# A change to a kernel

A Trainium2 kernel in Tile for eight cores. Each change is traced through the code before it is run; then its result is given, and at the end why.

## The inputs

From the reference program:

~~~python
kernel_name = 'mk_xattn_ffn_d1_seqx_r4_7722c1'
~~~

The reference program's inputs, by name, type and shape, before any split over the cores:

~~~text
x: bfloat16 [32, 128, 256]
ctx_512: bfloat16 [32, 128, 128]
L0_xattn_Wq: bfloat16 [256, 256]
L0_xattn_bq: bfloat16 [256]
L0_xattn_Wk: bfloat16 [128, 256]
L0_xattn_bk: bfloat16 [256]
L0_xattn_Wv: bfloat16 [128, 256]
L0_xattn_bv: bfloat16 [256]
L0_xattn_Wo: bfloat16 [256, 256]
L0_xattn_bo: bfloat16 [256]
L0_ffn_router_w: bfloat16 [256, 8]
L0_ffn_router_b: bfloat16 [8]
L0_ffn_routed_w1: bfloat16 [8, 256, 128]
L0_ffn_routed_w3: bfloat16 [8, 256, 128]
L0_ffn_routed_w2: bfloat16 [8, 128, 256]
L0_ffn_shared_w1: bfloat16 [2, 256, 128]
L0_ffn_shared_w3: bfloat16 [2, 256, 128]
L0_ffn_shared_w2: bfloat16 [2, 128, 256]
~~~

## The kernel

This version passes the check below.

~~~python
import concourse.bass as bass
import concourse.tile as tile
from concourse import mybir
from concourse.libnrt import PhysicalAddress, get_dma_mask_from_physical, logical_to_physical_core_id
from concourse.masks import make_identity
NCORE = 8
F32 = mybir.dt.float32
BF = mybir.dt.bfloat16
FP = mybir.dt.float16
U32 = mybir.dt.uint32
ACT = mybir.ActivationFunctionType
ALU = mybir.AluOpType
AX = mybir.AxisListType
NH = 16
DK = 16
EPS = 1e-5
def input_shard_spec():
    rows = (("core_a", "core_b", "hbm"), None, None)
    return {"x": rows, "ctx_512": rows}
def kernel(tc: tile.TileContext, ins: dict, outs: list) -> None:
    nc = tc.nc
    out = outs[0]
    x_d, ctx_d = ins["x"], ins["ctx_512"]
    V, S, G, T = nc.vector, nc.scalar, nc.gpsimd, nc.tensor
    with (
        tc.sbuf_pool(name="const", bufs=1) as cp,
        tc.sbuf_pool(name="work", bufs=1) as wk,
        tc.sbuf_pool(name="ring", bufs=4) as rg,
        tc.tile_pool(name="ps_s", bufs=4, space=bass.MemoryType.PSUM) as ps_s,
        tc.tile_pool(name="ps_w", bufs=2, space=bass.MemoryType.PSUM) as ps_w,
        tc.tile_pool(name="ps_a", bufs=1, space=bass.MemoryType.PSUM) as ps_a,
    ):
        xs = cp.tile([128, 4, 256], BF, name="xs")
        cs = cp.tile([128, 4, 128], BF, name="cs")
        wq = cp.tile([128, 2, 256], BF, name="wq")
        wk_ = cp.tile([128, 256], BF, name="wk_")
        wv = cp.tile([128, 256], BF, name="wv")
        wo = cp.tile([128, 2, 256], BF, name="wo")
        rw = cp.tile([128, 2, 8], BF, name="rw")
        w1 = cp.tile([128, 10, 2, 128], BF, name="w1")
        w3 = cp.tile([128, 10, 2, 128], BF, name="w3")
        w2 = cp.tile([128, 10, 256], BF, name="w2")
        bz = cp.tile([128, 1032], BF, name="bz")
        land = cp.tile([128, 2, NCORE, 2, 256], BF, name="land")
        xr = x_d.rearrange("b p d -> p b d")
        nc.sync.dma_start(out=xs[:, 0:2, :], in_=xr[:, 0:2, :])
        nc.scalar.dma_start(out=cs[:], in_=ctx_d.rearrange("b p d -> p b d"))
        nc.sync.dma_start(out=xs[:, 2:4, :], in_=xr[:, 2:4, :])
        nc.scalar.dma_start(out=wk_[:], in_=ins["L0_xattn_Wk"][:, :])
        nc.sync.dma_start(out=wq[:], in_=ins["L0_xattn_Wq"].rearrange("(p k) n -> p k n", k=2))
        nc.sync.dma_start(out=wv[:], in_=ins["L0_xattn_Wv"][:, :])
        G.memset(bz[:], 0.0)
        for i, n in enumerate(("bq", "bk", "bv", "bo")):
            nc.gpsimd.dma_start(out=bz[0:1, i * 256:(i + 1) * 256], in_=ins["L0_xattn_" + n][:].unsqueeze(0))
        nc.gpsimd.dma_start(out=bz[0:1, 1024:1032], in_=ins["L0_ffn_router_b"][:].unsqueeze(0))
        nc.sync.dma_start(out=wo[:], in_=ins["L0_xattn_Wo"].rearrange("(p k) n -> p k n", k=2))
        nc.sync.dma_start(out=rw[:], in_=ins["L0_ffn_router_w"].rearrange("(p k) e -> p k e", k=2))
        nc.sync.dma_start(out=w1[:, 8:10], in_=ins["L0_ffn_shared_w1"].rearrange("e (p k) h -> p e k h", k=2))
        nc.sync.dma_start(out=w3[:, 8:10], in_=ins["L0_ffn_shared_w3"].rearrange("e (p k) h -> p e k h", k=2))
        nc.sync.dma_start(out=w2[:, 8:10], in_=ins["L0_ffn_shared_w2"].rearrange("e p d -> p e d"))
        nc.sync.dma_start(out=w1[:, 0:8], in_=ins["L0_ffn_routed_w1"].rearrange("e (p k) h -> p e k h", k=2))
        nc.sync.dma_start(out=w3[:, 0:8], in_=ins["L0_ffn_routed_w3"].rearrange("e (p k) h -> p e k h", k=2))
        nc.sync.dma_start(out=w2[:, 0:8], in_=ins["L0_ffn_routed_w2"].rearrange("e p d -> p e d"))
        idb = cp.tile([128, 128], BF, name="idb")
        idf = cp.tile([128, 128], FP, name="idf")
        ones = cp.tile([128, 256], BF, name="ones")
        vaug = cp.tile([128, 4, NH, DK + 1], FP, name="vaug")
        mhalf = cp.tile([128, 4], F32, name="mhalf")
        iot = cp.tile([128, 8], F32, name="iot")
        par = cp.tile([128, 2], F32, name="par")
        pi = cp.tile([128, 1], mybir.dt.int32, name="pi")
        pj = cp.tile([128, 1], mybir.dt.int32, name="pj")
        make_identity(nc, idb[:])
        V.tensor_copy(idf[:], idb[:])
        V.memset(ones[:], 1.0)
        V.memset(vaug[:], 1.0)
        V.memset(mhalf[:], -0.5)
        G.iota(iot[:], pattern=[[1, 8]], base=0, channel_multiplier=0, allow_small_or_imprecise_dtypes=True)
        G.iota(pi[:], pattern=[[1, 1]], base=0, channel_multiplier=1)
        V.tensor_scalar(pj[:], pi[:], 4, 1, op0=ALU.logical_shift_right, op1=ALU.bitwise_and)
        V.tensor_copy(par[:, 1:2], pj[:])
        V.tensor_scalar(par[:, 0:1], par[:, 1:2], -1.0, 1.0, op0=ALU.mult, op1=ALU.add)
        def rstd(mv, n, tag):
            ve = wk.tile([128, n], F32, name="ve" + tag)
            rs = wk.tile([128, n], F32, name="rs" + tag)
            G.tensor_scalar(ve[:], mv[:, :, 1], EPS, None, op0=ALU.add)
            G.tensor_tensor(rs[:], ve[:], mhalf[:, 0:n], op=ALU.pow)
            return rs
        ctT = wk.tile([128, 4, 128], BF, name="ctT")
        pt = ps_w.tile([128, 4, 128], BF, name="pt", tag="w")
        for b in range(4):
            T.transpose(pt[:, b, :], cs[:, b, :], idb[:])
        V.tensor_copy(ctT[:], pt[:])
        ke = [wk.tile([128, 2, 512], FP, name="ke%d" % p) for p in range(2)]
        ctTf = ctT[:].rearrange("p b t -> p (b t)")
        for m in range(2):
            pk = ps_s.tile([128, 512], F32, name="pk", tag="s")
            T.matmul(pk[:], lhsT=wk_[:, m * 128:(m + 1) * 128], rhs=ctTf, start=True, stop=False)
            for hh in range(2):
                T.matmul(pk[:, hh * 256:(hh + 1) * 256], lhsT=bz[:, 256 + m * 128:256 + (m + 1) * 128], rhs=ones[:], start=False, stop=hh == 1)
            V.tensor_scalar(ke[0][:, m, :], pk[:], par[:, 0:1], None, op0=ALU.mult)
            S.mul(ke[1][:, m, :], pk[:], par[:, 1:2])
        for h in range(2):
            pv = ps_s.tile([128, 2, 256], F32, name="pv", tag="s")
            for j in range(2):
                b = 2 * h + j
                T.matmul(pv[:, j, :], lhsT=ctT[:, b, :], rhs=wv[:], start=True, stop=False)
                T.matmul(pv[:, j, :], lhsT=ones[:, 0:128], rhs=bz[:, 512:768], start=False, stop=True)
            S.copy(vaug[:, 2 * h:2 * h + 2, :, 0:DK], pv[:].rearrange("p b (h d) -> p b h d", d=DK))
        xn2T = wk.tile([128, 2, 512], FP, name="xn2T")
        gb = wk.tile([128, 8, 512], FP, name="gb")
        accs = []
        def attention(h):
            mv = wk.tile([128, 2, 2], F32, name="mv%d" % h)
            for j in range(2):
                st = rg.tile([128, 6], F32, name="st")
                V.bn_stats(st[:], xs[:, 2 * h + j, :])
                V.bn_aggr(mv[:, j, :], st[:])
            rs = rstd(mv, 2, "a%d" % h)
            xn = rg.tile([128, 2, 256], FP, name="xn")
            for j in range(2):
                V.tensor_scalar(xn[:, j, :], xs[:, 2 * h + j, :], mv[:, j, 0:1], rs[:, j:j + 1], op0=ALU.subtract, op1=ALU.mult)
            px = ps_w.tile([128, 2, 256], FP, name="px", tag="w")
            for k in range(2):
                for j in range(2):
                    T.transpose(px[:, k, j * 128:(j + 1) * 128], xn[:, j, k::2], idf[:])
            xT = rg.tile([128, 2, 256], FP, name="xT")
            V.tensor_copy(xT[:], px[:])
            pq = ps_w.tile([128, 2, 256], F32, name="pq", tag="w")
            for m in range(2):
                T.matmul(pq[:, m, :], lhsT=bz[:, m * 128:(m + 1) * 128], rhs=ones[:], start=True, stop=False)
                for k in range(2):
                    T.matmul(pq[:, m, :], lhsT=wq[:, k, m * 128:(m + 1) * 128], rhs=xT[:, k, :], start=False, stop=k == 1)
            qT = rg.tile([128, 2, 256], FP, name="qT")
            V.tensor_copy(qT[:], pq[:])
            acc = ps_a.tile([128, 2, 256], F32, name="acc%d" % h)
            accs.append(acc)
            mv2 = wk.tile([128, 2, 2], F32, name="mw%d" % h)
            T.matmul(acc[:], lhsT=idb[:], rhs=xs[:, 2 * h:2 * h + 2, :], start=True, stop=False, skip_group_check=True)
            for j in range(2):
                b = 2 * h + j
                ets = []
                pss = [ps_s.tile([128, 2, 2, 128], F32, name="psc", tag="s") for _ in range(4)]
                for m in range(2):
                    for p in range(2):
                        for g in range(4):
                            r = slice(32 * g, 32 * g + 32)
                            T.matmul(pss[g][:, m, p, :], lhsT=ke[p][r, m, b * 128:(b + 1) * 128], rhs=qT[r, m, j * 128:(j + 1) * 128], start=True, stop=True, skip_group_check=True)
                for g in range(4):
                    et = rg.tile([128, 2, 2, 128], BF, name="et", bufs=8)
                    S.activation(et[:], pss[g][:], ACT.Exp, scale=0.25)
                    ets.append(et)
                po = ps_w.tile([128, NH, DK + 1], F32, name="po", tag="w")
                for g in range(4):
                    for m in range(2):
                        for p in range(2):
                            hd = m * 8 + 2 * g + p
                            T.matmul(po[:, hd, :], lhsT=ets[g][:, m, p, :], rhs=vaug[:, b, hd, :], start=True, stop=True, skip_group_check=True)
                rz = rg.tile([128, NH], F32, name="rz")
                V.reciprocal(rz[:], po[:, :, DK])
                on = rg.tile([128, NH, DK], FP, name="on")
                V.tensor_tensor(on[:], po[:, :, 0:DK], rz[:].unsqueeze(2).to_broadcast([128, NH, DK]), op=ALU.mult)
                onf = on[:].rearrange("p h d -> p (h d)")
                pot = ps_w.tile([128, 2, 128], FP, name="pot", tag="w")
                for k in range(2):
                    T.transpose(pot[:, k, :], onf[:, k::2], idf[:])
                oT = rg.tile([128, 2, 128], FP, name="oT")
                V.tensor_copy(oT[:], pot[:])
                a = acc[:, j, :]
                T.matmul(a, lhsT=ones[:, 0:128], rhs=bz[:, 768:1024], start=False, stop=False, skip_group_check=True)
                for k in range(2):
                    T.matmul(a, lhsT=oT[:, k, :], rhs=wo[:, k, :], start=False, stop=k == 1, skip_group_check=True)
                st = rg.tile([128, 6], F32, name="st")
                V.bn_stats(st[:], a)
                V.bn_aggr(mv2[:, j, :], st[:])
            rs2 = rstd(mv2, 2, "b%d" % h)
            xn2 = rg.tile([128, 2, 256], FP, name="xn2")
            for j in range(2):
                V.tensor_scalar(xn2[:, j, :], acc[:, j, :], mv2[:, j, 0:1], rs2[:, j:j + 1], op0=ALU.subtract, op1=ALU.mult)
            px2 = ps_w.tile([128, 2, 256], FP, name="px2", tag="w")
            for k in range(2):
                for j in range(2):
                    T.transpose(px2[:, k, j * 128:(j + 1) * 128], xn2[:, j, k::2], idf[:])
            V.tensor_copy(xn2T[:, :, h * 256:(h + 1) * 256], px2[:])
        def router(h):
            pl = ps_w.tile([128, 2, 8], F32, name="pl", tag="w")
            for j in range(2):
                T.matmul(pl[:, j, :], lhsT=ones[:, 0:128], rhs=bz[:, 1024:1032], start=True, stop=False, skip_group_check=True)
                for k in range(2):
                    T.matmul(pl[:, j, :], lhsT=xn2T[:, k, h * 256 + j * 128:h * 256 + (j + 1) * 128], rhs=rw[:, k, :], start=False, stop=k == 1, skip_group_check=True)
            lg = rg.tile([128, 2, 8], F32, name="lg")
            V.tensor_copy(lg[:], pl[:])
            mx = rg.tile([128, 2, 8], F32, name="mx")
            ix = rg.tile([128, 2, 8], U32, name="ix")
            for j in range(2):
                V.max(out=mx[:, j, :], in_=lg[:, j, :])
                V.max_index(ix[:, j, :], mx[:, j, :], lg[:, j, :])
            ixf = rg.tile([128, 2, 2], F32, name="ixf")
            V.tensor_copy(ixf[:], ix[:, :, 0:2])
            d = rg.tile([128, 2, 1], F32, name="d")
            V.tensor_tensor(d[:], mx[:, :, 0:1], mx[:, :, 1:2], op=ALU.subtract)
            th = rg.tile([128, 2, 1], F32, name="th")
            S.activation(th[:], d[:], ACT.Tanh, scale=0.5)
            gt = rg.tile([128, 2, 2], F32, name="gt")
            V.tensor_scalar(gt[:, :, 0:1], th[:], 0.5, 0.5, op0=ALU.mult, op1=ALU.add)
            V.tensor_scalar(gt[:, :, 1:2], th[:], -0.5, 0.5, op0=ALU.mult, op1=ALU.add)
            oh = rg.tile([128, 2, 2, 8], F32, name="oh")
            iob = iot[:].unsqueeze(1).to_broadcast([128, 2, 8])
            gts = rg.tile([128, 2, 8], FP, name="gts")
            for i in range(2):
                V.tensor_tensor(oh[:, i], iob, ixf[:, :, i:i + 1].to_broadcast([128, 2, 8]), op=ALU.is_equal)
                V.tensor_tensor(oh[:, i], oh[:, i], gt[:, :, i:i + 1].to_broadcast([128, 2, 8]), op=ALU.mult)
            V.tensor_tensor(gts[:], oh[:, 0], oh[:, 1], op=ALU.add)
            for e in range(0, 8, 2):
                pg = ps_w.tile([128, 2, 256], F32, name="pg", tag="w")
                for i in range(2):
                    for j in range(2):
                        T.matmul(pg[:, i, j * 128:(j + 1) * 128], lhsT=gts[:, j, e + i:e + i + 1].to_broadcast([128, 128]), rhs=idf[:], start=True, stop=True, skip_group_check=True)
                S.copy(gb[:, e:e + 2, h * 256:(h + 1) * 256], pg[:])
        res = cp.tile([128, 4, 256], BF, name="res")
        def ffn(h):
            acc = accs[h]
            hs = slice(h * 256, (h + 1) * 256)
            order = [8, 9, 0, 1, 2, 3, 4, 5, 6, 7]
            for n, e in enumerate(order):
                p1 = ps_s.tile([128, 256], F32, name="p1", tag="s")
                p3 = ps_s.tile([128, 256], F32, name="p3", tag="s")
                for k in range(2):
                    T.matmul(p1[:], lhsT=w1[:, e, k, :], rhs=xn2T[:, k, hs], start=k == 0, stop=k == 1)
                for k in range(2):
                    T.matmul(p3[:], lhsT=w3[:, e, k, :], rhs=xn2T[:, k, hs], start=k == 0, stop=k == 1)
                s = rg.tile([128, 256], BF, name="s")
                S.activation(s[:], p1[:], ACT.Silu)
                if e < 8:
                    sg = rg.tile([128, 256], BF, name="sg")
                    V.tensor_tensor(sg[:], s[:], gb[:, e, hs], op=ALU.mult)
                    s = sg
                m = rg.tile([128, 256], BF, name="m")
                V.tensor_tensor(m[:], s[:], p3[:], op=ALU.mult)
                for j in range(2):
                    T.matmul(acc[:, j, :], lhsT=m[:, j * 128:(j + 1) * 128], rhs=w2[:, e, :], start=False, stop=n == 9, skip_group_check=True)
            S.copy(res[:, 2 * h, :], acc[:, 0, :])
            V.tensor_copy(res[:, 2 * h + 1, :], acc[:, 1, :])
        outr = out.rearrange("(r b) p d -> p r b d", b=4)
        def send(cc, h):
            recv = cc.sems[h]
            for arm in tc.SwitchCoreId([mybir.EngineType.Pool], n=256):
                rank = arm.logical % NCORE
                root = arm.logical - rank
                me = arm.pa.phys
                if rank == 0:
                    total = 0
                    for r in range(1, NCORE):
                        src = logical_to_physical_core_id(root + r, arm.node_id_4, trn_type="TRN2")
                        total += bin(get_dma_mask_from_physical(src, me)).count("1")
                    if h == 0:
                        cc.wait_entry_barrier(synchronizes=[land[:]])
                    cc.wait_inc(recv, total, acquire=[land[:, h]])
                    nc.gpsimd.dma_start(outr[:, 0, 2 * h:2 * h + 2, :], res[:, 2 * h:2 * h + 2, :])
                    for j in range(2):
                        nc.gpsimd.dma_start(outr[:, 1:, 2 * h + j, :], land[:, h, 1:, j, :])
                else:
                    dst = logical_to_physical_core_id(root, arm.node_id_4, trn_type="TRN2")
                    pa = PhysicalAddress.from_phys(dst, node_id=arm.node_id_4)
                    cc.remote_dma(
                        land[:, h, rank, :, :], res[:, 2 * h:2 * h + 2, :], remote_sem=recv,
                        pid=pa.pnc, routing_id=pa.rid, dma_engine_mask=get_dma_mask_from_physical(me, dst),
                    )
        attention(0)
        router(0)
        attention(1)
        router(1)
        with tc.collective(replica_groups=[list(range(NCORE))], shared_outs=[land[:]], sems=2) as cc:
            ffn(0)
            send(cc, 0)
            ffn(1)
            send(cc, 1)
~~~

## The check

Each version is built for the chip and then run in the instruction-level simulator with its race detector on. The run must end, and the outputs must be finite and agree with the reference within bounds. A version can fail by a data race, a semaphore race, a deadlock, NaN or inf, wrong values, a read of memory that it has not written, or a refusal by the build. The simulator fills memory that was never written with NaN and refuses most reads of bytes that still belong to an earlier tile. Tile gives a tile its slot at its first write; tiles of one tag take their slots in the order in which the code first writes them, while other ready work may be reordered; a deadlock over slots is found when the kernel is built.

## Change 1, to the kernel above

~~~diff
--- before.py
+++ after.py
@@ -8,9 +8,10 @@
 BF = mybir.dt.bfloat16
 FP = mybir.dt.float16
 U32 = mybir.dt.uint32
+I32 = mybir.dt.int32
 ACT = mybir.ActivationFunctionType
 ALU = mybir.AluOpType
-AX = mybir.AxisListType
+ET = mybir.EngineType
 NH = 16
 DK = 16
 EPS = 1e-5
@@ -21,7 +22,7 @@
     nc = tc.nc
     out = outs[0]
     x_d, ctx_d = ins["x"], ins["ctx_512"]
-    V, S, G, T = nc.vector, nc.scalar, nc.gpsimd, nc.tensor
+    V, S, G, T, SP = nc.vector, nc.scalar, nc.gpsimd, nc.tensor, nc.sync
     with (
         tc.sbuf_pool(name="const", bufs=1) as cp,
         tc.sbuf_pool(name="work", bufs=1) as wk,
@@ -33,7 +34,7 @@
         xs = cp.tile([128, 4, 256], BF, name="xs")
         cs = cp.tile([128, 4, 128], BF, name="cs")
         wq = cp.tile([128, 2, 256], BF, name="wq")
-        wk_ = cp.tile([128, 256], BF, name="wk_")
+        wkk = cp.tile([128, 256], BF, name="wkk")
         wv = cp.tile([128, 256], BF, name="wv")
         wo = cp.tile([128, 2, 256], BF, name="wo")
         rw = cp.tile([128, 2, 8], BF, name="rw")
@@ -41,210 +42,329 @@
         w3 = cp.tile([128, 10, 2, 128], BF, name="w3")
         w2 = cp.tile([128, 10, 256], BF, name="w2")
         bz = cp.tile([128, 1032], BF, name="bz")
-        land = cp.tile([128, 2, NCORE, 2, 256], BF, name="land")
-        xr = x_d.rearrange("b p d -> p b d")
-        nc.sync.dma_start(out=xs[:, 0:2, :], in_=xr[:, 0:2, :])
-        nc.scalar.dma_start(out=cs[:], in_=ctx_d.rearrange("b p d -> p b d"))
-        nc.sync.dma_start(out=xs[:, 2:4, :], in_=xr[:, 2:4, :])
-        nc.scalar.dma_start(out=wk_[:], in_=ins["L0_xattn_Wk"][:, :])
-        nc.sync.dma_start(out=wq[:], in_=ins["L0_xattn_Wq"].rearrange("(p k) n -> p k n", k=2))
-        nc.sync.dma_start(out=wv[:], in_=ins["L0_xattn_Wv"][:, :])
-        G.memset(bz[:], 0.0)
-        for i, n in enumerate(("bq", "bk", "bv", "bo")):
-            nc.gpsimd.dma_start(out=bz[0:1, i * 256:(i + 1) * 256], in_=ins["L0_xattn_" + n][:].unsqueeze(0))
-        nc.gpsimd.dma_start(out=bz[0:1, 1024:1032], in_=ins["L0_ffn_router_b"][:].unsqueeze(0))
-        nc.sync.dma_start(out=wo[:], in_=ins["L0_xattn_Wo"].rearrange("(p k) n -> p k n", k=2))
-        nc.sync.dma_start(out=rw[:], in_=ins["L0_ffn_router_w"].rearrange("(p k) e -> p k e", k=2))
-        nc.sync.dma_start(out=w1[:, 8:10], in_=ins["L0_ffn_shared_w1"].rearrange("e (p k) h -> p e k h", k=2))
-        nc.sync.dma_start(out=w3[:, 8:10], in_=ins["L0_ffn_shared_w3"].rearrange("e (p k) h -> p e k h", k=2))
-        nc.sync.dma_start(out=w2[:, 8:10], in_=ins["L0_ffn_shared_w2"].rearrange("e p d -> p e d"))
-        nc.sync.dma_start(out=w1[:, 0:8], in_=ins["L0_ffn_routed_w1"].rearrange("e (p k) h -> p e k h", k=2))
-        nc.sync.dma_start(out=w3[:, 0:8], in_=ins["L0_ffn_routed_w3"].rearrange("e (p k) h -> p e k h", k=2))
-        nc.sync.dma_start(out=w2[:, 0:8], in_=ins["L0_ffn_routed_w2"].rearrange("e p d -> p e d"))
+        lands = [cp.tile([128, NCORE, n, 256], BF, name="land%d" % n) for n in (3, 1)]
+        res = cp.tile([128, 4, 256], BF, name="res")
         idb = cp.tile([128, 128], BF, name="idb")
         idf = cp.tile([128, 128], FP, name="idf")
-        ones = cp.tile([128, 256], BF, name="ones")
+        ones = cp.tile([128, 512], BF, name="ones")
         vaug = cp.tile([128, 4, NH, DK + 1], FP, name="vaug")
         mhalf = cp.tile([128, 4], F32, name="mhalf")
         iot = cp.tile([128, 8], F32, name="iot")
         par = cp.tile([128, 2], F32, name="par")
-        pi = cp.tile([128, 1], mybir.dt.int32, name="pi")
-        pj = cp.tile([128, 1], mybir.dt.int32, name="pj")
-        make_identity(nc, idb[:])
-        V.tensor_copy(idf[:], idb[:])
-        V.memset(ones[:], 1.0)
-        V.memset(vaug[:], 1.0)
-        V.memset(mhalf[:], -0.5)
-        G.iota(iot[:], pattern=[[1, 8]], base=0, channel_multiplier=0, allow_small_or_imprecise_dtypes=True)
-        G.iota(pi[:], pattern=[[1, 1]], base=0, channel_multiplier=1)
-        V.tensor_scalar(pj[:], pi[:], 4, 1, op0=ALU.logical_shift_right, op1=ALU.bitwise_and)
-        V.tensor_copy(par[:, 1:2], pj[:])
-        V.tensor_scalar(par[:, 0:1], par[:, 1:2], -1.0, 1.0, op0=ALU.mult, op1=ALU.add)
-        def rstd(mv, n, tag):
-            ve = wk.tile([128, n], F32, name="ve" + tag)
-            rs = wk.tile([128, n], F32, name="rs" + tag)
-            G.tensor_scalar(ve[:], mv[:, :, 1], EPS, None, op0=ALU.add)
-            G.tensor_tensor(rs[:], ve[:], mhalf[:, 0:n], op=ALU.pow)
-            return rs
+        pi = cp.tile([128, 1], I32, name="pi")
+        pj = cp.tile([128, 1], I32, name="pj")
+        gpad = cp.tile([128, 4, 128], FP, name="gpad")
+        sel = cp.tile([128, 2, 128], FP, name="sel")
+        actd = cp.tile([128, 2], F32, name="actd")
         ctT = wk.tile([128, 4, 128], BF, name="ctT")
-        pt = ps_w.tile([128, 4, 128], BF, name="pt", tag="w")
-        for b in range(4):
-            T.transpose(pt[:, b, :], cs[:, b, :], idb[:])
-        V.tensor_copy(ctT[:], pt[:])
         ke = [wk.tile([128, 2, 512], FP, name="ke%d" % p) for p in range(2)]
-        ctTf = ctT[:].rearrange("p b t -> p (b t)")
-        for m in range(2):
-            pk = ps_s.tile([128, 512], F32, name="pk", tag="s")
-            T.matmul(pk[:], lhsT=wk_[:, m * 128:(m + 1) * 128], rhs=ctTf, start=True, stop=False)
-            for hh in range(2):
-                T.matmul(pk[:, hh * 256:(hh + 1) * 256], lhsT=bz[:, 256 + m * 128:256 + (m + 1) * 128], rhs=ones[:], start=False, stop=hh == 1)
-            V.tensor_scalar(ke[0][:, m, :], pk[:], par[:, 0:1], None, op0=ALU.mult)
-            S.mul(ke[1][:, m, :], pk[:], par[:, 1:2])
-        for h in range(2):
-            pv = ps_s.tile([128, 2, 256], F32, name="pv", tag="s")
-            for j in range(2):
-                b = 2 * h + j
-                T.matmul(pv[:, j, :], lhsT=ctT[:, b, :], rhs=wv[:], start=True, stop=False)
-                T.matmul(pv[:, j, :], lhsT=ones[:, 0:128], rhs=bz[:, 512:768], start=False, stop=True)
-            S.copy(vaug[:, 2 * h:2 * h + 2, :, 0:DK], pv[:].rearrange("p b (h d) -> p b h d", d=DK))
+        qT = wk.tile([128, 4, 2, 128], FP, name="qT")
+        rza = wk.tile([128, 4, NH], F32, name="rza")
         xn2T = wk.tile([128, 2, 512], FP, name="xn2T")
         gb = wk.tile([128, 8, 512], FP, name="gb")
-        accs = []
-        def attention(h):
-            mv = wk.tile([128, 2, 2], F32, name="mv%d" % h)
-            for j in range(2):
+        acc = ps_a.tile([128, 4, 256], F32, name="acc")
+        xr = x_d.rearrange("b p d -> p b d")
+        def wview(n):
+            return ins[n].rearrange("e (p k) h -> p e k h", k=2)
+        with tc.manual_schedule(engines={ET.PE, ET.Activation, ET.DVE, ET.Pool, ET.SP}):
+            SP.dma_start(out=xs[:, 0:2, :], in_=xr[:, 0:2, :])
+            S.dma_start(out=cs[:], in_=ctx_d.rearrange("b p d -> (b p) d").rearrange("(p j) d -> p j d", j=4))
+            V.memset(ones[:], 1.0)
+            make_identity(nc, idb[:])
+            V.memset(bz[:].bitcast(F32), 0.0)
+            S.dma_start(out=wkk[:], in_=ins["L0_xattn_Wk"][:, :])
+            SP.dma_start(out=wq[:], in_=ins["L0_xattn_Wq"].rearrange("(p k) n -> p k n", k=2))
+            def bias(eng, i, n, w=256):
+                eng.dma_start(out=bz[0:1, i * 256:i * 256 + w], in_=ins[n][:].unsqueeze(0))
+            bias(S, 1, "L0_xattn_bk")
+            bias(S, 0, "L0_xattn_bq")
+            SP.dma_start(out=wv[:], in_=ins["L0_xattn_Wv"][:, :])
+            bias(SP, 2, "L0_xattn_bv")
+            SP.dma_start(out=xs[:, 2:4, :], in_=xr[:, 2:4, :])
+            SP.dma_start(out=wo[:], in_=ins["L0_xattn_Wo"].rearrange("(p k) n -> p k n", k=2))
+            bias(SP, 3, "L0_xattn_bo")
+            bias(SP, 4, "L0_ffn_router_b", 8)
+            SP.dma_start(out=rw[:], in_=ins["L0_ffn_router_w"].rearrange("(p k) e -> p k e", k=2))
+            SP.dma_start(out=w1[:, 8:10], in_=wview("L0_ffn_shared_w1"))
+            SP.dma_start(out=w3[:, 8:10], in_=wview("L0_ffn_shared_w3"))
+            SP.dma_start(out=w2[:, 8:10], in_=ins["L0_ffn_shared_w2"].rearrange("e p d -> p e d"))
+            SP.dma_start(out=w1[:, 0:8], in_=wview("L0_ffn_routed_w1"))
+            SP.dma_start(out=w3[:, 0:8], in_=wview("L0_ffn_routed_w3"))
+            SP.dma_start(out=w2[:, 0:8], in_=ins["L0_ffn_routed_w2"].rearrange("e p d -> p e d"))
+            wm = ps_w.tile([128, 512], F32, name="wm", tag="w")
+            for _ in range(7):
+                T.matmul(wm[:], lhsT=ones[:, 0:128], rhs=ones[:], start=True, stop=True)
+            S.activation(actd[:], wm[:, 0:2], ACT.Exp, scale=0.0)
+            V.memset(mhalf[:], -0.5)
+            V.memset(vaug[:, :, :, DK:DK + 1], 1.0)
+            V.memset(gpad[:].bitcast(F32), 0.0)
+            G.iota(pi[:], pattern=[[1, 1]], base=0, channel_multiplier=1)
+            V.tensor_scalar(pj[:], pi[:], 4, 1, op0=ALU.logical_shift_right, op1=ALU.bitwise_and)
+            V.tensor_copy(par[:, 1:2], pj[:])
+            V.tensor_scalar(par[:, 0:1], par[:, 1:2], -1.0, 1.0, op0=ALU.mult, op1=ALU.add)
+            G.iota(iot[:], pattern=[[1, 8]], base=0, channel_multiplier=0, allow_small_or_imprecise_dtypes=True)
+            V.tensor_copy(idf[:], idb[:])
+            def rstd(mv, tag):
+                rs = wk.tile([128, 1], F32, name="rs" + tag)
+                ve = wk.tile([128, 1], F32, name="ve" + tag)
+                V.tensor_scalar(ve[:], mv[:, 1:2], EPS, None, op0=ALU.add)
+                G.tensor_tensor(rs[:], ve[:], mhalf[:, 0:1], op=ALU.pow)
+                return rs
+            def stats(src, tag):
                 st = rg.tile([128, 6], F32, name="st")
-                V.bn_stats(st[:], xs[:, 2 * h + j, :])
-                V.bn_aggr(mv[:, j, :], st[:])
-            rs = rstd(mv, 2, "a%d" % h)
-            xn = rg.tile([128, 2, 256], FP, name="xn")
-            for j in range(2):
-                V.tensor_scalar(xn[:, j, :], xs[:, 2 * h + j, :], mv[:, j, 0:1], rs[:, j:j + 1], op0=ALU.subtract, op1=ALU.mult)
-            px = ps_w.tile([128, 2, 256], FP, name="px", tag="w")
-            for k in range(2):
+                mv = wk.tile([128, 2], F32, name="mv" + tag)
+                V.bn_stats(st[:], src)
+                V.bn_aggr(mv[:], st[:])
+                return mv, rstd(mv, tag)
+            LN = {}
+            def ls(b):
+                LN[b] = stats(xs[:, b, :], "a%d" % b)
+            def ln(b, eng):
+                mv, rs = LN[b]
+                xn = rg.tile([128, 256], FP, name="xn")
+                eng.tensor_scalar(xn[:], xs[:, b, :], mv[:, 0:1], rs[:, 0:1], op0=ALU.subtract, op1=ALU.mult)
+                LN[b] = xn
+            def lt(b):
+                px = ps_w.tile([128, 2, 128], FP, name="px", tag="w")
+                for k in range(2):
+                    T.transpose(px[:, k, :], LN[b][:, k::2], idf[:])
+                xT = rg.tile([128, 2, 128], FP, name="xT")
+                V.tensor_copy(xT[:], px[:])
+                LN[b] = xT
+            def lq(b):
+                pq = ps_w.tile([128, 2, 128], F32, name="pq", tag="w")
+                for m in range(2):
+                    T.matmul(pq[:, m, :], lhsT=bz[:, m * 128:(m + 1) * 128], rhs=ones[:, 0:128], start=True, stop=False)
+                    for k in range(2):
+                        T.matmul(pq[:, m, :], lhsT=wq[:, k, m * 128:(m + 1) * 128], rhs=LN[b][:, k, :], start=False, stop=k == 1)
+                V.tensor_copy(qT[:, b], pq[:])
+            def ctxt():
+                pt = ps_w.tile([128, 4, 128], BF, name="pt", tag="w")
+                for j in range(4):
+                    T.transpose(pt[:, j, :], cs[:, j, :], idb[:])
+                V.tensor_copy(ctT[:].rearrange("d b (j q) -> d b j q", j=4), pt[:].rearrange("d j (b q) -> d b j q", b=4))
+            def kproj(m):
+                pk = ps_s.tile([128, 512], F32, name="pk", tag="s")
+                T.matmul(pk[:], lhsT=wkk[:, m * 128:(m + 1) * 128], rhs=ctT[:].rearrange("p b t -> p (b t)"), start=True, stop=False)
+                T.matmul(pk[:], lhsT=bz[:, 256 + m * 128:256 + (m + 1) * 128], rhs=ones[:], start=False, stop=True)
+                V.tensor_scalar(ke[0][:, m, :], pk[:], par[:, 0:1], None, op0=ALU.mult)
+                S.mul(ke[1][:, m, :], pk[:], par[:, 1:2])
+            def vproj(h):
+                pv = ps_s.tile([128, 2, 256], F32, name="pv", tag="s")
                 for j in range(2):
-                    T.transpose(px[:, k, j * 128:(j + 1) * 128], xn[:, j, k::2], idf[:])
-            xT = rg.tile([128, 2, 256], FP, name="xT")
-            V.tensor_copy(xT[:], px[:])
-            pq = ps_w.tile([128, 2, 256], F32, name="pq", tag="w")
-            for m in range(2):
-                T.matmul(pq[:, m, :], lhsT=bz[:, m * 128:(m + 1) * 128], rhs=ones[:], start=True, stop=False)
-                for k in range(2):
-                    T.matmul(pq[:, m, :], lhsT=wq[:, k, m * 128:(m + 1) * 128], rhs=xT[:, k, :], start=False, stop=k == 1)
-            qT = rg.tile([128, 2, 256], FP, name="qT")
-            V.tensor_copy(qT[:], pq[:])
-            acc = ps_a.tile([128, 2, 256], F32, name="acc%d" % h)
-            accs.append(acc)
-            mv2 = wk.tile([128, 2, 2], F32, name="mw%d" % h)
-            T.matmul(acc[:], lhsT=idb[:], rhs=xs[:, 2 * h:2 * h + 2, :], start=True, stop=False, skip_group_check=True)
-            for j in range(2):
-                b = 2 * h + j
-                ets = []
-                pss = [ps_s.tile([128, 2, 2, 128], F32, name="psc", tag="s") for _ in range(4)]
-                for m in range(2):
-                    for p in range(2):
-                        for g in range(4):
-                            r = slice(32 * g, 32 * g + 32)
-                            T.matmul(pss[g][:, m, p, :], lhsT=ke[p][r, m, b * 128:(b + 1) * 128], rhs=qT[r, m, j * 128:(j + 1) * 128], start=True, stop=True, skip_group_check=True)
+                    T.matmul(pv[:, j, :], lhsT=ctT[:, 2 * h + j, :], rhs=wv[:], start=True, stop=False)
+                    T.matmul(pv[:, j, :], lhsT=ones[:, 0:128], rhs=bz[:, 512:768], start=False, stop=True)
+                V.tensor_copy(vaug[:, 2 * h:2 * h + 2, :, 0:DK], pv[:].rearrange("p b (h d) -> p b h d", d=DK))
+            ETS = {}
+            def sc(b):
+                ETS[b] = []
                 for g in range(4):
+                    ps = ps_s.tile([128, 2, 2, 128], F32, name="psc", tag="s")
+                    r = slice(32 * g, 32 * g + 32)
+                    for m in range(2):
+                        for p in range(2):
+                            T.matmul(ps[:, m, p, :], lhsT=ke[p][r, m, b * 128:(b + 1) * 128], rhs=qT[r, b, m, :], start=True, stop=True, skip_group_check=True)
                     et = rg.tile([128, 2, 2, 128], BF, name="et", bufs=8)
-                    S.activation(et[:], pss[g][:], ACT.Exp, scale=0.25)
-                    ets.append(et)
+                    S.activation(et[:], ps[:], ACT.Exp, scale=0.25)
+                    ETS[b].append(et)
+            ON = {}
+            def av(b):
                 po = ps_w.tile([128, NH, DK + 1], F32, name="po", tag="w")
                 for g in range(4):
                     for m in range(2):
                         for p in range(2):
                             hd = m * 8 + 2 * g + p
-                            T.matmul(po[:, hd, :], lhsT=ets[g][:, m, p, :], rhs=vaug[:, b, hd, :], start=True, stop=True, skip_group_check=True)
-                rz = rg.tile([128, NH], F32, name="rz")
-                V.reciprocal(rz[:], po[:, :, DK])
+                            T.matmul(po[:, hd, :], lhsT=ETS[b][g][:, m, p, :], rhs=vaug[:, b, hd, :], start=True, stop=True, skip_group_check=True)
+                V.reciprocal(rza[:, b, :], po[:, :, DK])
                 on = rg.tile([128, NH, DK], FP, name="on")
-                V.tensor_tensor(on[:], po[:, :, 0:DK], rz[:].unsqueeze(2).to_broadcast([128, NH, DK]), op=ALU.mult)
-                onf = on[:].rearrange("p h d -> p (h d)")
+                V.tensor_tensor(on[:], po[:, :, 0:DK], rza[:, b, :].unsqueeze(2).to_broadcast([128, NH, DK]), op=ALU.mult)
+                ON[b] = on
+            def ot(b):
+                onf = ON[b][:].rearrange("p h d -> p (h d)")
                 pot = ps_w.tile([128, 2, 128], FP, name="pot", tag="w")
                 for k in range(2):
                     T.transpose(pot[:, k, :], onf[:, k::2], idf[:])
                 oT = rg.tile([128, 2, 128], FP, name="oT")
                 V.tensor_copy(oT[:], pot[:])
-                a = acc[:, j, :]
-                T.matmul(a, lhsT=ones[:, 0:128], rhs=bz[:, 768:1024], start=False, stop=False, skip_group_check=True)
+                ON[b] = oT
+            def resid(h):
+                T.matmul(acc[:, 2 * h:2 * h + 2], lhsT=idb[:], rhs=xs[:, 2 * h:2 * h + 2, :], start=True, stop=False, skip_group_check=True)
+                for j in range(2):
+                    T.matmul(acc[:, 2 * h + j], lhsT=ones[:, 0:128], rhs=bz[:, 768:1024], start=False, stop=False, skip_group_check=True)
+            def wout(b):
                 for k in range(2):
-                    T.matmul(a, lhsT=oT[:, k, :], rhs=wo[:, k, :], start=False, stop=k == 1, skip_group_check=True)
-                st = rg.tile([128, 6], F32, name="st")
-                V.bn_stats(st[:], a)
-                V.bn_aggr(mv2[:, j, :], st[:])
-            rs2 = rstd(mv2, 2, "b%d" % h)
-            xn2 = rg.tile([128, 2, 256], FP, name="xn2")
-            for j in range(2):
-                V.tensor_scalar(xn2[:, j, :], acc[:, j, :], mv2[:, j, 0:1], rs2[:, j:j + 1], op0=ALU.subtract, op1=ALU.mult)
-            px2 = ps_w.tile([128, 2, 256], FP, name="px2", tag="w")
-            for k in range(2):
-                for j in range(2):
-                    T.transpose(px2[:, k, j * 128:(j + 1) * 128], xn2[:, j, k::2], idf[:])
-            V.tensor_copy(xn2T[:, :, h * 256:(h + 1) * 256], px2[:])
-        def router(h):
-            pl = ps_w.tile([128, 2, 8], F32, name="pl", tag="w")
-            for j in range(2):
-                T.matmul(pl[:, j, :], lhsT=ones[:, 0:128], rhs=bz[:, 1024:1032], start=True, stop=False, skip_group_check=True)
+                    T.matmul(acc[:, b, :], lhsT=ON[b][:, k, :], rhs=wo[:, k, :], start=False, stop=k == 1, skip_group_check=True)
+                LN[b] = stats(acc[:, b, :], "b%d" % b)
+            def na(b):
+                mv, rs = LN[b]
+                xn2 = rg.tile([128, 256], FP, name="xn2")
+                V.tensor_scalar(xn2[:], acc[:, b, :], mv[:, 0:1], rs[:, 0:1], op0=ALU.subtract, op1=ALU.mult)
+                LN[b] = xn2
+            def nt(b):
+                px2 = ps_w.tile([128, 2, 128], FP, name="px2", tag="w")
                 for k in range(2):
-                    T.matmul(pl[:, j, :], lhsT=xn2T[:, k, h * 256 + j * 128:h * 256 + (j + 1) * 128], rhs=rw[:, k, :], start=False, stop=k == 1, skip_group_check=True)
-            lg = rg.tile([128, 2, 8], F32, name="lg")
-            V.tensor_copy(lg[:], pl[:])
-            mx = rg.tile([128, 2, 8], F32, name="mx")
-            ix = rg.tile([128, 2, 8], U32, name="ix")
-            for j in range(2):
-                V.max(out=mx[:, j, :], in_=lg[:, j, :])
-                V.max_index(ix[:, j, :], mx[:, j, :], lg[:, j, :])
-            ixf = rg.tile([128, 2, 2], F32, name="ixf")
-            V.tensor_copy(ixf[:], ix[:, :, 0:2])
-            d = rg.tile([128, 2, 1], F32, name="d")
-            V.tensor_tensor(d[:], mx[:, :, 0:1], mx[:, :, 1:2], op=ALU.subtract)
-            th = rg.tile([128, 2, 1], F32, name="th")
-            S.activation(th[:], d[:], ACT.Tanh, scale=0.5)
-            gt = rg.tile([128, 2, 2], F32, name="gt")
-            V.tensor_scalar(gt[:, :, 0:1], th[:], 0.5, 0.5, op0=ALU.mult, op1=ALU.add)
-            V.tensor_scalar(gt[:, :, 1:2], th[:], -0.5, 0.5, op0=ALU.mult, op1=ALU.add)
-            oh = rg.tile([128, 2, 2, 8], F32, name="oh")
-            iob = iot[:].unsqueeze(1).to_broadcast([128, 2, 8])
-            gts = rg.tile([128, 2, 8], FP, name="gts")
-            for i in range(2):
-                V.tensor_tensor(oh[:, i], iob, ixf[:, :, i:i + 1].to_broadcast([128, 2, 8]), op=ALU.is_equal)
-                V.tensor_tensor(oh[:, i], oh[:, i], gt[:, :, i:i + 1].to_broadcast([128, 2, 8]), op=ALU.mult)
-            V.tensor_tensor(gts[:], oh[:, 0], oh[:, 1], op=ALU.add)
-            for e in range(0, 8, 2):
-                pg = ps_w.tile([128, 2, 256], F32, name="pg", tag="w")
-                for i in range(2):
-                    for j in range(2):
-                        T.matmul(pg[:, i, j * 128:(j + 1) * 128], lhsT=gts[:, j, e + i:e + i + 1].to_broadcast([128, 128]), rhs=idf[:], start=True, stop=True, skip_group_check=True)
-                S.copy(gb[:, e:e + 2, h * 256:(h + 1) * 256], pg[:])
-        res = cp.tile([128, 4, 256], BF, name="res")
-        def ffn(h):
-            acc = accs[h]
-            hs = slice(h * 256, (h + 1) * 256)
+                    T.transpose(px2[:, k, :], LN[b][:, k::2], idf[:])
+                V.tensor_copy(xn2T[:, :, b * 128:(b + 1) * 128], px2[:])
+            def router1(lo, n):
+                hs = slice(lo, lo + n)
+                pl = ps_w.tile([128, n, 8], F32, name="pl", tag="w")
+                for j in range(n):
+                    T.matmul(pl[:, j, :], lhsT=ones[:, 0:128], rhs=bz[:, 1024:1032], start=True, stop=False, skip_group_check=True)
+                    for k in range(2):
+                        T.matmul(pl[:, j, :], lhsT=xn2T[:, k, (lo + j) * 128:(lo + j + 1) * 128], rhs=rw[:, k, :], start=False, stop=k == 1, skip_group_check=True)
+                lg = rg.tile([128, n, 8], F32, name="lg")
+                V.tensor_copy(lg[:], pl[:])
+                mx = rg.tile([128, n, 8], F32, name="mx")
+                ix = rg.tile([128, n, 8], U32, name="ix")
+                for j in range(n):
+                    V.max(out=mx[:, j, :], in_=lg[:, j, :])
+                d = rg.tile([128, n, 1], F32, name="d")
+                V.tensor_tensor(d[:], mx[:, :, 0:1], mx[:, :, 1:2], op=ALU.subtract)
+                th = rg.tile([128, n, 1], F32, name="th")
+                S.activation(th[:], d[:], ACT.Tanh, scale=0.5)
+                for j in range(n):
+                    V.max_index(ix[:, j, :], mx[:, j, :], lg[:, j, :])
+                ixf = rg.tile([128, n, 2], F32, name="ixf")
+                V.tensor_copy(ixf[:], ix[:, :, 0:2])
+                oh = rg.tile([128, n, 2, 8], F32, name="oh")
+                V.tensor_tensor(oh[:], iot[:].unsqueeze(1).unsqueeze(1).to_broadcast([128, n, 2, 8]), ixf[:].unsqueeze(3).to_broadcast([128, n, 2, 8]), op=ALU.is_equal)
+                gt = rg.tile([128, n, 2], F32, name="gt")
+                V.tensor_scalar(gt[:, :, 0:1], th[:], 0.5, 0.5, op0=ALU.mult, op1=ALU.add)
+                V.tensor_scalar(gt[:, :, 1:2], th[:], -0.5, 0.5, op0=ALU.mult, op1=ALU.add)
+                V.tensor_tensor(oh[:], oh[:], gt[:].unsqueeze(3).to_broadcast([128, n, 2, 8]), op=ALU.mult)
+                gv = gpad[:, hs, :].rearrange("p n (lo c) -> p n c lo", lo=4)[:, :, 0:2, :]
+                V.tensor_tensor(gv, oh[:, :, 0, :].rearrange("p n (hi lo) -> p n hi lo", lo=4), oh[:, :, 1, :].rearrange("p n (hi lo) -> p n hi lo", lo=4), op=ALU.add)
+            GT = {}
+            def router2(lo, n):
+                pgt = ps_w.tile([128, n, 128], FP, name="pgt", tag="w")
+                for j in range(n):
+                    T.transpose(pgt[:, j, :], gpad[:, lo + j, :], idf[:])
+                gT = rg.tile([128, n, 128], FP, name="gT")
+                V.tensor_copy(gT[:], pgt[:])
+                GT[lo] = gT
+            def gbc(lo, n, e):
+                r = slice(32 * (e % 4), 32 * (e % 4) + 32)
+                pg = ps_w.tile([128, n * 128], F32, name="pg", tag="w")
+                T.matmul(pg[:], lhsT=sel[r, e // 4, :], rhs=GT[lo][r].rearrange("p n t -> p (n t)"), start=True, stop=True, skip_group_check=True)
+                S.copy(gb[:, e, lo * 128:(lo + n) * 128], pg[:])
+            ls(0)
+            ctxt()
+            ln(0, V)
+            lt(0)
+            kproj(0)
+            kproj(1)
+            lq(0)
+            sc(0)
+            ls(1)
+            ln(1, V)
+            vproj(0)
+            lt(1)
+            lq(1)
+            sc(1)
+            ls(2)
+            ln(2, G)
+            resid(0)
+            av(0)
+            lt(2)
+            ot(0)
+            lq(2)
+            vproj(1)
+            wout(0)
+            sc(2)
+            ls(3)
+            ln(3, G)
+            na(0)
+            av(1)
+            nt(0)
+            lt(3)
+            ot(1)
+            lq(3)
+            wout(1)
+            resid(1)
+            sc(3)
+            na(1)
+            av(2)
+            nt(1)
+            ot(2)
+            V.memset(sel[:].bitcast(F32), 0.0)
+            selv = sel[:].rearrange("p hi t -> p (hi t)")
+            idv = idf[:].rearrange("p (lo c) -> p lo c", lo=4)
+            for hi in range(2):
+                V.tensor_reduce(par[:, hi:hi + 1], idv[:, :, hi], axis=mybir.AxisListType.X, op=ALU.add)
+                V.tensor_scalar(sel[:, hi, :], sel[:, hi, :], par[:, hi:hi + 1], None, op0=ALU.add)
+            wout(2)
+            na(2)
+            nt(2)
+            router1(0, 3)
+            PP = {}
+            def up(key, lo, n, es):
+                w = n * 128
+                p1 = ps_s.tile([128, len(es), w], F32, name="p1", tag="s")
+                p3 = ps_s.tile([128, len(es), w], F32, name="p3", tag="s")
+                for p, wt in ((p1, w1), (p3, w3)):
+                    for i, e in enumerate(es):
+                        for k in range(2):
+                            T.matmul(p[:, i, :], lhsT=wt[:, e, k, :], rhs=xn2T[:, k, lo * 128:lo * 128 + w], start=k == 0, stop=k == 1, skip_group_check=True)
+                PP[key] = (p1, p3)
+            def mid(key, lo, n, es):
+                w = n * 128
+                p1, p3 = PP[key]
+                s = rg.tile([128, len(es), w], BF, name="s")
+                S.activation(s[:], p1[:], ACT.Silu)
+                if es[0] < 8:
+                    sg = rg.tile([128, len(es), w], BF, name="sg")
+                    V.tensor_tensor(sg[:], s[:], gb[:, es[0]:es[0] + len(es), lo * 128:lo * 128 + w], op=ALU.mult)
+                    s = sg
+                m = rg.tile([128, len(es), w], BF, name="m")
+                V.tensor_tensor(m[:], s[:], p3[:], op=ALU.mult)
+                PP[key] = m
+            def down(key, lo, n, es, last):
+                for i, e in enumerate(es):
+                    for j in range(n):
+                        T.matmul(acc[:, lo + j, :], lhsT=PP[key][:, i, j * 128:(j + 1) * 128], rhs=w2[:, e, :], start=False, stop=last and i == len(es) - 1, skip_group_check=True)
+            av(3)
             order = [8, 9, 0, 1, 2, 3, 4, 5, 6, 7]
-            for n, e in enumerate(order):
-                p1 = ps_s.tile([128, 256], F32, name="p1", tag="s")
-                p3 = ps_s.tile([128, 256], F32, name="p3", tag="s")
-                for k in range(2):
-                    T.matmul(p1[:], lhsT=w1[:, e, k, :], rhs=xn2T[:, k, hs], start=k == 0, stop=k == 1)
-                for k in range(2):
-                    T.matmul(p3[:], lhsT=w3[:, e, k, :], rhs=xn2T[:, k, hs], start=k == 0, stop=k == 1)
-                s = rg.tile([128, 256], BF, name="s")
-                S.activation(s[:], p1[:], ACT.Silu)
-                if e < 8:
-                    sg = rg.tile([128, 256], BF, name="sg")
-                    V.tensor_tensor(sg[:], s[:], gb[:, e, hs], op=ALU.mult)
-                    s = sg
-                m = rg.tile([128, 256], BF, name="m")
-                V.tensor_tensor(m[:], s[:], p3[:], op=ALU.mult)
-                for j in range(2):
-                    T.matmul(acc[:, j, :], lhsT=m[:, j * 128:(j + 1) * 128], rhs=w2[:, e, :], start=False, stop=n == 9, skip_group_check=True)
-            S.copy(res[:, 2 * h, :], acc[:, 0, :])
-            V.tensor_copy(res[:, 2 * h + 1, :], acc[:, 1, :])
-        outr = out.rearrange("(r b) p d -> p r b d", b=4)
-        def send(cc, h):
-            recv = cc.sems[h]
-            for arm in tc.SwitchCoreId([mybir.EngineType.Pool], n=256):
+            up(8, 0, 3, [8])
+            mid(8, 0, 3, [8])
+            ot(3)
+            up(9, 0, 3, [9])
+            wout(3)
+            mid(9, 0, 3, [9])
+            router2(0, 3)
+            gbc(0, 3, 0)
+            gbc(0, 3, 1)
+            down(8, 0, 3, [8], False)
+            na(3)
+            up(0, 0, 3, [0])
+            mid(0, 0, 3, [0])
+            nt(3)
+            down(9, 0, 3, [9], False)
+            for e in range(1, 8):
+                if e == 1:
+                    router1(3, 1)
+                if e == 4:
+                    router2(3, 1)
+                if e + 1 < 8:
+                    gbc(0, 3, e + 1)
+                up(e, 0, 3, [e])
+                mid(e, 0, 3, [e])
+                down(e - 1, 0, 3, [e - 1], False)
+            for e0 in (0, 4):
+                pg = ps_w.tile([128, 4, 128], F32, name="pgb", tag="w")
+                for lo in range(4):
+                    r = slice(32 * lo, 32 * lo + 32)
+                    T.matmul(pg[:, lo, :], lhsT=sel[r, e0 // 4, :], rhs=GT[3][r, 0, :], start=True, stop=True, skip_group_check=True)
+                S.copy(gb[:, e0:e0 + 4, 384:512], pg[:])
+            up(18, 3, 1, [8, 9])
+            mid(18, 3, 1, [8, 9])
+            down(7, 0, 3, [7], True)
+            S.copy(res[:, 0, :], acc[:, 0, :])
+            V.tensor_copy(res[:, 1, :], acc[:, 1, :])
+            S.copy(res[:, 2, :], acc[:, 2, :])
+        outr = out.rearrange("(r b) p d -> p b r d", b=4)
+        def send(cc, i, lo, n):
+            recv = cc.sems[i]
+            for arm in tc.SwitchCoreId([ET.Pool, ET.SP], n=256):
                 rank = arm.logical % NCORE
                 root = arm.logical - rank
                 me = arm.pa.phys
@@ -253,25 +373,29 @@
                     for r in range(1, NCORE):
                         src = logical_to_physical_core_id(root + r, arm.node_id_4, trn_type="TRN2")
                         total += bin(get_dma_mask_from_physical(src, me)).count("1")
-                    if h == 0:
-                        cc.wait_entry_barrier(synchronizes=[land[:]])
-                    cc.wait_inc(recv, total, acquire=[land[:, h]])
-                    nc.gpsimd.dma_start(outr[:, 0, 2 * h:2 * h + 2, :], res[:, 2 * h:2 * h + 2, :])
-                    for j in range(2):
-                        nc.gpsimd.dma_start(outr[:, 1:, 2 * h + j, :], land[:, h, 1:, j, :])
+                    if i == 0:
+                        cc.wait_entry_barrier(synchronizes=[lands[0][:], lands[1][:]])
+                    SP.dma_start(outr[:, lo:lo + n, 0, :], res[:, lo:lo + n, :])
+                    cc.wait_inc(recv, total, acquire=[lands[i][:]])
+                    for j in range(lo, lo + n):
+                        SP.dma_start(outr[:, j, 1:, :], lands[i][:, 1:, j - lo, :])
                 else:
                     dst = logical_to_physical_core_id(root, arm.node_id_4, trn_type="TRN2")
                     pa = PhysicalAddress.from_phys(dst, node_id=arm.node_id_4)
                     cc.remote_dma(
-                        land[:, h, rank, :, :], res[:, 2 * h:2 * h + 2, :], remote_sem=recv,
+                        lands[i][:, rank], res[:, lo:lo + n, :], remote_sem=recv,
                         pid=pa.pnc, routing_id=pa.rid, dma_engine_mask=get_dma_mask_from_physical(me, dst),
                     )
-        attention(0)
-        router(0)
-        attention(1)
-        router(1)
-        with tc.collective(replica_groups=[list(range(NCORE))], shared_outs=[land[:]], sems=2) as cc:
-            ffn(0)
-            send(cc, 0)
-            ffn(1)
-            send(cc, 1)
+        with tc.collective(replica_groups=[list(range(NCORE))], shared_outs=[lands[0][:], lands[1][:]], sems=2) as cc:
+            send(cc, 0, 0, 3)
+            with tc.manual_schedule(engines={ET.PE, ET.Activation, ET.DVE}):
+                prev = (18, [8, 9])
+                for e in range(0, 8, 2):
+                    up(20 + e, 3, 1, [e, e + 1])
+                    mid(20 + e, 3, 1, [e, e + 1])
+                    down(prev[0], 3, 1, prev[1], False)
+                    prev = (20 + e, [e, e + 1])
+                down(prev[0], 3, 1, prev[1], True)
+                S.copy(res[:, 3, 0:128], acc[:, 3, 0:128])
+                V.tensor_copy(res[:, 3, 128:256], acc[:, 3, 128:256])
+            send(cc, 1, 3, 1)
~~~

### Trace

1. The diff, in order.
- Names: `I32`, `ET` and `SP` are added; `wk_` becomes `wkk`.
- Buffers: `land` is split into `lands` (3 and 1 batches); `ones` widens to 512; `gpad`, `sel`, `actd` and `rza` are added; the accumulators become one `acc` of [128,4,256] F32.
- Loads: `cs` is loaded with four rows per partition; the memsets of `bz`, `gpad` and `sel` go through F32 bitcasts.
- Schedule: `manual_schedule` covers five engines, then three.
- Attention becomes per-batch helpers on PSUM tags "s" and "w".
- The router writes gates into `gpad`, transposes them, and broadcasts them with `sel` on 32-row slices.
- FFN: a 3-batch pass, then a 1-batch pass with paired experts and a new `pgb` tile.
- Send: Pool plus SP, two landings, two semaphores.

2. PSUM space. "s" holds 4 banks and "w" holds 2. `acc` is 4·256·4 = 4096 bytes, 2 banks. The sum is 8 of 8. The widest tiles are `pk` and `pgb` at 2048 bytes and `p1` with n=3 at 1536 bytes, so each fits one bank.

3. Does the new `cs` layout scramble context tokens? Row 4p+j lands in `cs[p, j]`. With p = 32b+q the row is 128b + 4q + j, so it stays in batch b. The copy views `pt` as (b q) and `ctT` as (j q), giving token position 32j+q. `kproj` and `vproj` both read this `ctT`, so keys and values share the permutation, and the softmax sum is unaffected by it.

4. Are all bytes written before use? `bz[:].bitcast(F32)` covers 516 words, all 1032 elements, before the bias DMAs. `vaug` gets column DK from its memset and columns 0:DK from `vproj(0)` and `vproj(1)`; `av(2)` comes after `vproj(1)`. `gpad` is zeroed whole. `wm` is written by matmuls before `actd` reads it, and Exp with scale 0.0 is finite. Nothing is unwritten.

5. Is the gate selection right? `gv` puts expert e = 4·hi+lo at column 32·lo+hi. After the transpose, partition 32·lo+hi of `gT` holds it. The reduce over `idv[:, :, hi]` gives 1 where p mod 32 equals hi, so `sel[:, hi, :]` is one on those rows. For e=5, rows 32:64 with hi=1 select partition 33, which holds expert 5. For e=7, partition 97 holds expert 7. The reuse of `par` comes after `kproj` has read it, and tracked dependencies order that. The values are right.

6. Can the fixed streams deadlock on slots? `et` has 8 slots: `sc(0)` and `sc(1)` fill them, `av(0)` precedes `sc(2)`, and `av(1)` precedes `sc(3)`. For "s", `up(8)` and `up(9)` take four; `up(0)` needs those freed by `mid(8)`, issued earlier. For "w", each of `pl`, `po`, `pot`, `pgt`, `pg` has its evacuation directly after its writes in code order. `router1` has VectorE waiting for `th`, and ScalarE reaches `th` with only earlier work ahead. `m` has 4 slots, with `down(e - 1)` following `mid(e)`. No cycle appears.

7. Accumulation flags. `resid(0)` starts bank 0 of `acc` and `resid(1)` bank 1; all later matmuls there use `start=False`. The two experts in one `p1` run group after group, each complete before the next start clears bits, so no partial sum is lost. `resid(1)` precedes `wout(2)` and `wout(3)`, so those add onto the residual.

8. Row tiles. Operands sliced to 32 partitions put a matmul on a row tile of the array. In `sc`, group g uses `r = slice(32 * g, 32 * g + 32)` and its own `ps` tile, so one bank sees one row tile; reuse of that slot follows an Exp. In `gbc`, each expert has its own `pg`, and the slot returns only after `S.copy`. Those close.

9. `pgb` differs. The lines are `pg = ps_w.tile([128, 4, 128], F32, name="pgb", tag="w")`, then for lo in 0..3 `T.matmul(pg[:, lo, :], lhsT=sel[r, e0 // 4, :], rhs=GT[3][r, 0, :], ...)` with `r = slice(32 * lo, 32 * lo + 32)`. At e0=0, lo=0 uses rows 0:32 and writes bytes 0:512 of the bank; lo=1 uses rows 32:64 and bytes 512:1024; lo=3 uses rows 96:128 and bytes 1536:2048. All four outputs span 128 partitions, hence every quadrant of one bank. e0=4 repeats it.

10. Does anything order those four? They are consecutive on TensorE, with no reader between them; `S.copy(gb[:, e0:e0 + 4, 384:512], pg[:])` comes after all four. The Trainium skill's TensorE page says matmuls in different row groups run concurrently, starting about 4 ns apart. Its PSUM page says different row tiles may not access one bank at the same time, that software must prevent it, and that such writes into one bank and quadrant raise a collision error. Disjoint columns do not help, since the RAM is the bank. Queue order for two TensorE instructions does not cover differing row tiles. The old router broadcast used `lhsT=gts[...]` over all 128 partitions, so this pattern is new. The conflict stands.

11. Remaining places. `outr[:, lo:lo + n, 0, :]` is [128,n,256] and matches `res`; `outr[:, j, 1:, :]` is [128,7,256] and matches `lands[i][:, 1:, j - lo, :]`. Each landing has its own semaphore, and `acquire` names the landing read. The engine carrying `cc.wait_inc` is not visible in the printed lines, so no fault is drawn from it. `ln(2, G)` touches SBUF only, which GpSimd may do.

12. Weighing: values, slots and accumulation hold. The one fault found is four unsynchronised row-tile writes into the single `pgb` bank, met on every core on any schedule, since program order places them back to back. The forecast is a PSUM bank conflict reported as a race.

Verdict before the run: it fails with a data race (chance of passing: 10 in 100).

### Result

The version failed with a data race.

~~~text
concourse.bass_interp.WorkerRaceCondition: Worker process crashed during simulation: 1 (exit code 1), 2 (exit code 1), 3 (exit code 1), 4 (exit code 1), 5 (exit code 1), 6 (exit code 1), 7 (exit code 1), 8 (exit code 1)
Worker 1 raised bass_rust.PsumBankConflict: PSUM bank conflict (core 0): PE WRITE(pgb_831) and the earlier PE WRITE(pgb_831) both use PSUM bank 5, partitions 0-31, and nothing orders them: the earlier instruction is PE instruction #610 and engine PE is only synchronized with PE instructions through #588. PSUM collision: two Tensor Engine matmuls from different row tiles (stationary operands at SBUF partitions 0 and 32, tiling mode 32x128) write the same PSUM bank quadrant (partitions 0-127 and 0-127) without ordering. The PE array runs different row tiles of one tiling mode concurrently; on tr [cut]
Prior Instruction I-832 :  PE Matmult out=[dt.float32@pgb_831_set:[[512, 128], [1, 128]]] in=[dt.float16@gT_760_set:[[128, 32], [1, 128]], dt.float16@sel_136_set:[[256, 32], [1, 128]]] start_tensor_calc=True stop_tensor_calc=True tile_size=(32, 128) tile_position=(0, 0) ldweights=False  layer=timed_kernel
Current Instruction I-833 :  PE Matmult out=[dt.float32@pgb_831_set+128:[[512, 128], [1, 128]]] in=[dt.float16@gT_760_set+4096:[[128, 32], [1, 128]], dt.float16@sel_136_set+8192:[[256, 32], [1, 128]]] start_tensor_calc=True stop_tensor_calc=True tile_size=(32, 128) tile_position=(32, 0) ldweights=False  layer=timed_kernel
Prior Instruction Traceback:
File "kernel.py", line 356, in kernel
T.matmul(pg[:, lo, :], lhsT=sel[r, e0 // 4, :], rhs=GT[3][r, 0, :], start=True, stop=True, skip_group_check=True)
~~~

## Trying a fix

Steps 9 and 10 found this fault: I-832 and I-833, row tiles (0, 0) and (32, 0), both write `pgb_831` in bank 5, with PE synchronized only through #588. One cure is to give each row tile its own PSUM tile; `gbc(3, 1, e)` supplies that within two "w" slots. `sc` and `gbc` already comply.

~~~diff
--- before.py
+++ after.py
@@ -350,10 +350,6 @@
                 mid(e, 0, 3, [e])
                 down(e - 1, 0, 3, [e - 1], False)
-            for e0 in (0, 4):
-                pg = ps_w.tile([128, 4, 128], F32, name="pgb", tag="w")
-                for lo in range(4):
-                    r = slice(32 * lo, 32 * lo + 32)
-                    T.matmul(pg[:, lo, :], lhsT=sel[r, e0 // 4, :], rhs=GT[3][r, 0, :], start=True, stop=True, skip_group_check=True)
-                S.copy(gb[:, e0:e0 + 4, 384:512], pg[:])
+            for e in range(8):
+                gbc(3, 1, e)
             up(18, 3, 1, [8, 9])
             mid(18, 3, 1, [8, 9])
~~~

Each expert now writes its own `pg`, and two live tiles never share a bank. The third matmul reuses the first slot only after its `S.copy`, which itself waits for the first matmul. All eight slices of `gb[:, e, 384:512]` are filled from `GT[3]`. Eight copies replace two, but every copy directly follows its matmul, so two slots suffice. The code after this point has not been simulated; a hidden fault in `send` or its SP reads is the remaining risk. Chance of passing: 82 in 100.

The patched version passed the check.

The run confirms that the patched version passes, sends included, though it was not run on a chip. The one hunk cures the fault: every row tile now writes its own `pg`, and a slot is reused after its `S.copy`. Given up is the batched `pgb` evacuation, with eight copies instead of two. No printed line shows another place to mend.

## Why change 1 failed

The deciding rule is in the message and in the Trainium skill's PSUM page: different row tiles may not write one bank quadrant at the same time, and software must order them. Before the change, `lhsT=gts[...]` and `rhs=idf[:]` spanned all 128 partitions, so the broadcasts packed into one `pg` formed no separate row tiles.

A chip would be harmed too: the PSUM page measures such writes as error 1004 at four or more fp32 columns per matmul, and these write 128.

The trace in hindsight. The forecast before the first run was right. Step 10 decided it, from the slices and offsets of step 9. Step 8's contrast holds. Step 2 leaves `wm`, `pv` and `psc`, also 2048 bytes wide, out of its widest tiles; each still fits one bank. Step 11 left open which engine carries `cc.wait_inc`: it executes nothing by default, and later accesses to the `acquire` buffers wait. The failing run ended before the sends could be judged; the patched version leaves them unchanged and passed.

To carry over. When matmuls sliced to part of the 128 contraction rows are packed into one PSUM tile, check whether row tiles of one tiling mode that start at different partitions write the same bank and quadrant with no wait or explicit drain between them; on trn2, queue order and disjoint columns do not separate such row tiles.
